# A change to a kernel

A Trainium2 kernel in raw Bass. Each change is traced through the code before it is run; then its result is given, and at the end why.

## The inputs

The reference program's inputs, by name, type and shape:

~~~text
L0_attn_x: float32 [16, 512, 128]
L0_attn_qkv_w: float32 [128, 128]
L0_attn_temp: float32 [16, 1]
L0_attn_out_w: float32 [128, 128]
L0_attn_out_b: float32 [128]
L0_ffn_W1: float32 [4, 128, 512]
L0_ffn_b1: float32 [4, 512]
L0_ffn_W2: float32 [4, 512, 128]
L0_ffn_b2: float32 [4, 128]
L0_ffn_Wg: float32 [128, 4]
L0_ffn_bg: float32 [4]
L1_attn_w_qkv: float32 [128, 384]
L1_attn_w_proj: float32 [128, 128]
L1_attn_b_proj: float32 [128]
L1_ffn_expert_sel: float32 [32, 128]
L1_ffn_keys: float32 [32, 128, 64]
L1_ffn_values: float32 [32, 64, 128]
~~~

## The kernel

This version passes the check below. Parts that the changes do not touch are left out, as marked.

~~~python
from contextlib import ExitStack
import numpy as np
import concourse.bass as bass
from concourse import mybir
ALU = mybir.AluOpType
ACT = mybir.ActivationFunctionType
AXX = mybir.AxisListType.X
F32 = mybir.dt.float32
F32R = mybir.dt.float32r
BF16 = mybir.dt.bfloat16
FP16 = mybir.dt.float16
P = 128
D = 128
BATCH, SEQ = 16, 512
BLK = SEQ // P
TILES = BATCH
PAIRS = TILES // 2
HEADS, HD = 16, 8
E0, FF0 = 4, 512
# ... lines 20 to 28 left out
GROUPS, HPG = 4, 4
VC = 3 * HD + 1
# ... lines 31 to 38 left out
def token_constants():
# ... lines 40 to 46 left out
    for part in range(3):
# ... lines 48 to 50 left out
    small = np.zeros((P, 64), np.float32)
    small[0:4, 0] = small[4:8, 1] = small[8:12, 2] = 1
    small[0, 3] = small[1, 4] = small[2, 5] = 1
# ... lines 54 to 85 left out
def macaron(nc, x_in, w, const, out):
    whole = ExitStack()
    with whole:
        def sem(name):
            return whole.enter_context(nc.semaphore(name))
        def persistent(name, shape, dt=F32):
            return whole.enter_context(nc.sbuf_tensor(name, shape, dt))
        ps = whole.enter_context(nc.psum_tensor("ps", [P, 8, 512], F32))
        x = persistent("x", [P, TILES * BLK, D])
        ident = persistent("ident", [P, P])
        ident_b = persistent("ident_b", [P, P], BF16)
        small = persistent("small", [P, 64])
# ... lines 98 to 101 left out
        router1 = persistent("router1", [P, E1])
# ... lines 103 to 110 left out
        def early_sb(name, shape, dt=F32):
            return early.enter_context(nc.sbuf_tensor(name, shape, dt))
        stage = [early_sb(f"stage{b}", [P, 2048]) for b in range(2)]
        w1_hl = early_sb("w1_hl", [P, 2, E0, FF0], F32R)
        w2_hl = early_sb("w2_hl", [P, 2, FB0, E0 * D], F32R)
        sel_expert = early_sb("sel_expert", [P, E0, P], BF16)
        gate_w = early_sb("gate_w", [P, E0])
        gate_b = early_sb("gate_b", [P, E0])
        bias_m = early_sb("bias_m", [P, 2, 512], BF16)
        ones3 = early_sb("ones3", [P, P], BF16)
# ... lines 121 to 127 left out
        qkv_f = early_sb("qkv_f", [P, 2, P])
        qkvT_hl = early_sb("qkvT_hl", [P, 2, P], F32R)
        out_b0 = early_sb("out_b0", [P, D])
        temp_b = early_sb("temp_b", [P, HEADS])
        temp_ind = early_sb("temp_ind", [P, HEADS])
        head_rows = early_sb("head_rows", [P, P])
        with ExitStack() as once_own:
            bias_f = once_own.enter_context(nc.sbuf_tensor("bias_f", [P, 2, 512], F32))
            bias_p = once_own.enter_context(nc.sbuf_tensor("bias_p", [P, 3, 2, 512], BF16))
            bias_r = once_own.enter_context(nc.sbuf_tensor("bias_r", [P, 2, 2, 512], F32))
        ffn0_own = ExitStack()
        def ffn0_sb(name, shape, dt=F32):
            return ffn0_own.enter_context(nc.sbuf_tensor(name, shape, dt))
# ... lines 141 to 146 left out
        def att0_sb(name, shape, dt=F32):
            return att0_own.enter_context(nc.sbuf_tensor(name, shape, dt))
# ... lines 149 to 165 left out
        def ffn1_memory():
            with ExitStack() as own:
                def sb(name, shape, dt=F32):
                    return own.enter_context(nc.sbuf_tensor(name, shape, dt))
# ... lines 170 to 181 left out
        def late_sb(name, shape, dt=F32):
            return late.enter_context(nc.sbuf_tensor(name, shape, dt))
        w_qk = late_sb("w_qk", [P, 4, 2, P], F32R)
        w_v = late_sb("w_v", [P, P])
        w_o = late_sb("w_o", [P, P])
        out_b1 = late_sb("out_b1", [P, D])
        stack_sel = late_sb("stack_sel", [P, GROUPS, 4, P], F32R)
# ... lines 189 to 192 left out
        ident_r = late_sb("ident_r", [P, P], F32R)
        k_pad = late_sb("k_pad", [P, HEADS, SEQ], F32R)
# ... lines 195 to 197 left out
        shift = late_sb("shift", [P, 2, BLK, P], F32R)
        with ExitStack() as once_own:
            stage_l = [once_own.enter_context(nc.sbuf_tensor(f"stage_l{b}", [P, 2048], F32)) for b in range(2)]
# ... lines 201 to 204 left out
        v_parts = [late_sb(f"v_parts{b}", [P, BLK, HEADS, VC], BF16) for b in range(2)]
        o_sum = late_sb("o_sum", [P, HPG * BLK, HD])
        o_rcp = late_sb("o_rcp", [P, HPG * BLK])
        o_all = late_sb("o_all", [P, BLK, D])
        oT = late_sb("oT", [P, SEQ])
# ... lines 210 to 215 stand in the diff
        def sig(ph, name):
            ph = KIND[ph]
            if (ph, name) not in signals:
                signals[ph, name] = sem(f"{name}_{ph}")
            return signals[ph, name]
        class Chain:
# ... lines 222 to 226 left out
            def step(self, ins):
                self.n += 1
                return ins.then_inc(self.s, 1)
            def settle(self):
                self.eng.wait_ge(self.s, self.t * self.per + self.n)
# ... lines 232 to 234 left out
        def pass_wait(eng, s, value):
            if eng not in passed:
                passed[eng] = sem(f"passed{len(passed)}")
            eng.wait_ge(s, value)
            eng.sem_inc(passed[eng], 1)
# ... lines 240 to 269 left out
        PASS1, PASS2, OB, MISC = 0, 2, 6, 7
# ... lines 271 to 278 left out
        views = w
        staged = [(v, n) for v, n in views["staged"]]
        @block.sync
# ... lines 282 to 309 stand in the diff
                    (out_b1[:], views["out_b1"].partition_broadcast(P)),
                    (cos_t[:], const["cos"]), (sin_t[:], const["sin"])]):
                sp.dma_start(dst, src).then_inc(sig(4, "tables"), 16)
            for n, (v, cols) in enumerate(views["staged_late"]):
                m = n + len(staged)
                sp.dma_start(stage_l[n][:, 0:cols], v).then_inc(w_in, 16)
                sp.wait_ge(w_in, 16 * (m + 1))
            ov = out.rearrange("t (p b) d -> p t b d", p=P)
            with sp.Fori(0, TILES) as t:
                sp.wait_ge(sig(5, "x_done"), (t + TILES) * 4 + 4)
                sp.dma_start(ov[:, bass.ds(t, 1)], xs[:, bass.ds(t, 1)]).then_inc(stored, 16)
            sp.wait_ge(stored, 16 * TILES)
        @block.gpsimd
        def _(pool):
            pool.memset(neg_half[:], -0.5)
            pool.memset(ones3[:], 0.0)
            pool.memset(bias_f[:], 0.0).then_inc(setup, 1)
            for b in range(2):
                last = pool.memset(onehotT[b][:], 0.0)
            last.then_inc(setup, 1)
            def rstd_of(ph):
                def head(t, p):
                    ve = sig(ph, "var_eps")
                    pass_wait(pool, sig(ph, "meanvar"), t + 1)
                    pool.tensor_scalar(var_eps[:], meanvar[:, :, 1], LN_EPS, None, ALU.add).then_inc(ve, 1)
# ... lines 335 to 338 left out
                def step(t, fb, more):
                    if fb == LEAD and more:
                        rstd_of(ph)(t + 1, 0)
                    if fb in POOL_FB:
                        pool.wait_ge(sig(ph, "hi"), t * FB1 + fb + 1)
                        s = fb % RING1
                        pool.tensor_tensor(m["lo"][:, s], m["m32"][:, s], m["hi"][:, s].bitcast(F32),
                                           ALU.subtract).then_inc(sig(ph, "lo_pool"), 1)
# ... lines 347 to 356 left out
            for ph in range(3):
                if ph == 1:
                    for b in range(2):
                        last = pool.memset(pi[b][:], 0.0)
                    last.then_inc(sig(1, "zeroed"), 1)
                with pool.Fori(FIRST[ph], FIRST[ph] + TILES) as t:
                    rstd_of(ph)(t, 0)
                    if ph == 1:
                        pool.wait_ge(sig(1, "xn"), t + 1)
                        xt = x[:, bass.ds(t * BLK, BLK), :]
                        pool.tensor_tensor(xt, xt, out_b0[:].unsqueeze(1).broadcast_to([P, BLK, D]),
                                           ALU.add).then_inc(sig(1, "biased"), 1)
                barrier(pool, ph + 1)
            for ph in (3, 4, 5):
                if ph in FFN1_PH:
                    m = ffn1_mem
                    for b in range(2):
                        last = pool.memset(m["gateT"][b][:], 0.0)
# ... lines 375 to 384 stand in the diff
                        pool.tensor_tensor(xt, xt, out_b1[:].unsqueeze(1).broadcast_to([P, BLK, D]),
                                           ALU.add).then_inc(sig(4, "biased"), 1)
                    def x_low(t, p):
# ... lines 388 to 390 left out
                    def rope_sum(t, a):
# ... lines 392 to 394 left out
                        pool.tensor_tensor(rope[:, 2], rope[:, 0], rope[:, 1],
                                           ALU.add).then_inc(sig(4, "rope_sum"), 1)
# ... lines 397 to 400 left out
                    def value_rest(t, p, i):
                        pool.wait_ge(sig(4, "v_part"), t * 2 + i + 1)
                        parts = v_parts[p][:, :, :, HD * i:HD * i + HD]
# ... lines 404 to 407 left out
                    def step4(t, p, h, more):
# ... lines 409 to 415 left out
                        pool.wait_ge(sig(4, "prob"), t * 2 * HEADS + 2 * h + 2)
# ... lines 417 to 421 left out
                        if h in (7, 8) and more:
                            rope_low(n, q, h - 7)
                        if h in (9, 12) and more:
# ... lines 425 to 435 stand in the diff
                            step4(t, p, h, True)
                    def body4(t, p, more):
                        for h in range(EARLY, HEADS):
# ... lines 439 to 445 left out
        def _(act):
            def copy(o, i):
                return act.activation(o, i, ACT.Copy)
            def transposed(ph, t, p):
                act.wait_ge(sig(ph, "tr"), t + 1)
                copy(xnT[:], wide(TR)).then_inc(sig(ph, "xnT"), 1)
                copy(xnT_hl[p][:, 0, :], wide(TR)).then_inc(sig(ph, "x_hi"), 1)
            def ffn0(ph):
                def hot(t, p):
                    act.wait_ge(sig(ph, "hotT"), t + 1)
                    src = wide(SM, dt=BF16)[0:3 * E0, 512:1024]
                    copy(onehotT[p][0:3 * E0, :], src).then_inc(sig(ph, "onehotT"), 1)
                def head(t, p):
                    transposed(ph, t, p)
                    if ph == 0:
                        act.wait_ge(setup, 2)
                    hot(t, p)
                def body(t, p, more):
                    for fb in range(FB0):
# ... lines 465 to 467 left out
                        copy(g_hi[:, fb, :], g32[:, fb, :]).then_inc(sig(ph, "g_hi"), 1)
# ... lines 469 to 473 left out
            def ffn1(ph):
# ... lines 475 to 482 left out
                def high(t, fb):
                    act.wait_ge(sig(ph, "m"), t * FB1 + fb + 1)
                    copy(m["hi"][:, fb % RING1], m["m32"][:, fb % RING1]).then_inc(sig(ph, "hi"), 1)
                def y_out(t):
                    act.wait_ge(sig(ph, "y"), t + 1)
                    copy(m["yT"][:], wide(Y1)).then_inc(sig(ph, "yT"), 1)
                def step(t, p, fb, more, before=None):
                    act.wait_ge(sig(ph, "h"), t * FB1 + fb + 1)
                    act.activation(m["relu"][:, fb % 4, :], wide(h1_bank[fb]), ACT.Relu)\
                       .then_inc(sig(ph, "relu"), 1)
                    if fb > 0:
                        high(t, fb - 1)
                    elif before is not None:
                        high(before, FB1 - 1)
                    if more and fb == 8:
                        transposed(ph, t + 1, 1 - p)
                    if more and fb == 10:
                        sigmoid(t + 1, 1 - p)
                    if more and fb == 15:
                        gateT(t + 1, 1 - p)
                def head(t, p):
                    transposed(ph, t, p)
                    sigmoid(t, p)
                    act.wait_ge(sig(ph, "zeroed"), 1 + FIRST[ph] // TILES)
# ... lines 507 to 521 left out
            def attention0():
                ph = 1
                def step(t, k, here):
                    if here(0):
                        act.wait_ge(sig(ph, "piT"), t + 1)
                        copy(piT[:], wide(PT)).then_inc(sig(ph, "piT_sb"), 1)
                    if here(1):
                        act.wait_ge(sig(ph, "s_shift"), t + 2)
                        act.activation(sexp[:], sexp[:], ACT.Exp).then_inc(sig(ph, "s_exp"), 1)
                    if here(2):
                        transposed(ph, t + 2, k % 2)
                    if here(0):
                        act.wait_ge(sig(ph, "pi_rows"), t + 1)
                        act.activation(pi_rows[:], wide(PR), ACT.Copy, accum_out=pi_sum[:])\
                           .then_inc(sig(ph, "pi_sum"), 1)
                    if here(2):
                        act.wait_ge(sig(ph, "w"), t + 3)
                        a = (k + 2) % 4
                        act.activation(wsq[a][:], wide(WT), ACT.Square, accum_out=norm2[:])\
                           .then_inc(sig(ph, "wsq"), 1)
                        copy(w32[a][:], wide(WT)).then_inc(sig(ph, "w32"), 1)
                three_deep(act, step)
            def attention1():
                ph = 4
                one_row = small[:, 10:11]
                def queries(t, g, dst, name):
                    act.wait_ge(sig(ph, name), t * GROUPS + g + 1)
                    copy(dst, wide(MISC)).then_inc(sig(ph, name + "_sb"), 1)
                def key_pads(t, g):
# ... lines 551 to 555 left out
                    last.then_inc(sig(ph, "k_pad"), 1)
                def head_a(t, p):
                    act.wait_ge(sig(ph, "tr"), t + 1)
                    copy(xnT[:], wide(MISC)).then_inc(sig(ph, "xnT"), 1)
                    copy(xnT_hl[p][:, 0, :], wide(MISC)).then_inc(sig(ph, "x_hi"), 1)
                def head_b(t, p):
                    act.wait_ge(sig(ph, "v"), t + 1)
                    copy(v32[:], rows4(MISC)).then_inc(sig(ph, "v32"), 1)
                    part(t, p, 0)
                def part(t, p, i):
# ... lines 566 to 570 left out
                    copy(v_parts[p][:, :, :, HD * i:HD * i + HD], src[:].rearrange("p b (h d) -> p b h d", d=HD))\
                        .then_inc(sig(ph, "v_part" if i < 2 else "v_parts"), 1)
                def rope_high(t, p, a):
                    act.wait_ge(sig(ph, "rope_sum"), t * 2 + a + 1)
                    copy(qk_hl[p][:, a, 0], rope[:, 2]).then_inc(sig(ph, "qk_hi"), 1)
                def exps(t, h):
                    s = h % HP
                    for half in range(2):
                        act.wait_ge(sig(ph, "st"), t * 2 * HEADS + 2 * h + half + 1)
# ... lines 580 to 582 left out
                def project(t):
                    act.wait_ge(sig(ph, "oT"), t + 1)
                    copy(oT[:], wide(MISC)).then_inc(sig(ph, "oT_sb"), 1)
# ... lines 586 to 624 left out
                def head(t, p):
# ... lines 626 to 631 left out
                    act.wait_ge(sig(ph, "zeroed"), 1)
# ... lines 633 to 661 left out
        def _(dve):
            def copy(o, i):
                return dve.tensor_copy(o, i)
            def sub(o, a, b):
                return dve.tensor_tensor(o, a, b, ALU.subtract)
            once = Chain(dve, sem("dve_once"), 0)
# ... lines 668 to 674 stand in the diff
                    last = once.step(sub(pieces[1], src, pieces[0].bitcast(F32)))
                once.settle()
                dve.sem_inc(stage_free, 1)
            def flat(ap):
                dims = "abcd"[:len(ap.shape) - 1]
                return ap if len(ap.shape) == 2 else ap.rearrange(f"p {' '.join(dims)} -> p ({' '.join(dims)})")
# ... lines 681 to 684 left out
            def normalise(ph, t, part):
                if part == 0:
# ... lines 687 to 695 left out
                else:
                    dve.wait_ge(sig(ph, "rstd"), t + 1)
                    for b in range(BLK):
                        last = dve.tensor_scalar(xn[:, b, :], x_block(ph, t, b),
                                                 meanvar[:, b, 0:1], rstd[:, b:b + 1],
                                                 ALU.subtract, ALU.mult)
                    last.then_inc(sig(ph, "xn"), 1)
# ... lines 703 to 740 stand in the diff
                def route(t, p):
                    rc.tile(t)
                    dve.wait_ge(sig(ph, "lg"), t + 1)
                    lg = ps[:, SM, 0:BLK * E0].rearrange("p (b e) -> p b e", e=E0)
                    bc = [P, BLK, E0]
                    rc.step(dve.tensor_tensor(logit[:], lg, gate_b[:].unsqueeze(1).broadcast_to(bc), ALU.add))
                    rc.settle()
                    rc.step(dve.tensor_reduce(best[:], logit[:], AXX, ALU.max))
                    rc.settle()
                    rc.step(dve.tensor_tensor(equal[:], logit[:], best[:].unsqueeze(2).broadcast_to(bc),
                                              ALU.is_equal))
                    rc.settle()
                    rc.step(dve.tensor_tensor(equal[:], equal[:], small[:, 6:10].unsqueeze(1).broadcast_to(bc),
                                              ALU.mult))
                    rc.settle()
                    rc.step(dve.tensor_reduce(first[:], equal[:], AXX, ALU.max))
                    rc.settle()
                    rc.step(dve.tensor_tensor(logit[:], equal[:], first[:].unsqueeze(2).broadcast_to(bc),
                                              ALU.is_equal))
                    rc.settle()
                    rc.step(dve.tensor_scalar(half_hot[p][:], logit[:], 0.5, None, ALU.mult))
# ... lines 762 to 765 left out
                    dve.sem_inc(sig(ph, "hot"), 1)
                def masked(t, p, e):
                    dve.wait_ge(sig(ph, "mask"), t * E0 + e + 1)
                    dve.tensor_tensor(x_masked[p][:, e], xnT_hl[p][:].bitcast(F32),
                                      wide(MASK + e % 2).unsqueeze(1).broadcast_to([P, 2, SEQ]),
                                      ALU.mult).then_inc(sig(ph, "x_masked"), 1)
                def g_low(t, fb):
                    dve.wait_ge(sig(ph, "g_hi"), t * FB0 + fb + 1)
                    sub(g_lo[:, fb], g32[:, fb], g_hi[:, fb].bitcast(F32)).then_inc(sig(ph, "g_lo"), 1)
                def add_y(t, p, tb):
                    dve.wait_ge(sig(ph, "y"), t * BLK + tb + 1)
                    xt = x_block(ph, t, tb)
                    for e in range(E0):
                        last = dve.scalar_tensor_tensor(
                            out=xt, in0=ps[:, Y0 + tb % 2, e * D:e * D + D].unsqueeze(1),
                            scalar=half_hot[p][:, tb, e:e + 1],
                            in1=xt, op0=ALU.mult, op1=ALU.add)
                        ac.step(last)
                        ac.settle()
                    dve.sem_inc(sig(ph, "x_done"), 1)
                def head(t, p):
                    if ph == 0:
# ... lines 788 to 797 stand in the diff
                    if more:
                        if ph == 0 and p == 1:
                            dve.wait_ge(x_rest, 16)
# ... lines 801 to 816 left out
            def ffn1(ph):
                m = ffn1_mem
                rc = Chain(dve, sig(ph, "route_steps"), 11)
                def top(t, stage):
                    if stage == 0:
# ... lines 822 to 825 left out
                        dve.sem_inc(sig(ph, "logit"), 1)
# ... lines 827 to 843 left out
                    if stage == 3:
# ... lines 845 to 847 left out
                        dve.sem_inc(sig(ph, "gates"), 1)
# ... lines 849 to 861 left out
                def add_y(t):
                    dve.wait_ge(sig(ph, "y_rows"), t + 1)
                    dve.scalar_tensor_tensor(out=x_tile(ph, t), in0=rows4(TR), scalar=0.5, in1=x_tile(ph, t),
                                             op0=ALU.mult, op1=ALU.add).then_inc(sig(ph, "x_done"), 4)
                def step(t, p, fb, more, before=None):
                    dve.wait_ge(sig(ph, "relu"), t * FB1 + fb + 1)
                    dve.tensor_tensor(m["m32"][:, fb % RING1], m["relu"][:, fb % 4], wide(G1 + fb % 2),
                                      ALU.mult).then_inc(sig(ph, "m"), 1)
                    if fb > 0:
                        low(t, fb - 1)
                    elif before is not None:
                        low(before, FB1 - 1)
                    if more and fb in (LEAD, LEAD + 1):
                        normalise(ph, t + 1, fb - LEAD)
                    if more and fb == 9:
                        x_low(ph, t + 1, 1 - p)
                    if more and fb in (10, 11, 12, 13):
                        top(t + 1, fb - 10)
# ... lines 880 to 897 left out
            def attention0():
# ... lines 899 to 901 left out
                def scaled(t):
# ... lines 903 to 911 left out
                    dve.sem_inc(sig(ph, "norm_ind"), 1)
# ... lines 913 to 920 left out
                def softmax(t, p):
# ... lines 922 to 929 left out
                    dve.sem_inc(sig(ph, "pi"), 1)
# ... lines 931 to 946 left out
                def attended(t, k):
                    dve.wait_ge(sig(ph, "w32"), t + 1)
                    dve.scalar_tensor_tensor(out=outT[:], in0=w32[k][:], scalar=dots[:, 0:1], in1=pi_rows[:],
                                             op0=ALU.mult, op1=ALU.mult).then_inc(sig(ph, "outT"), 1)
                def add_y(t):
                    dve.wait_ge(sig(ph, "biased"), t + 1)
                    dve.wait_ge(sig(ph, "y"), t + 1)
                    dve.tensor_tensor(x_tile(ph, t), x_tile(ph, t), rows4(YA), ALU.add)\
                       .then_inc(sig(ph, "x_done"), 4)
                def step(t, k, here):
                    if here(1):
                        scaled(t + 1)
                    if here(2):
                        normalise(ph, t + 2, 1)
                    if here(1):
                        shifted(t + 1)
                    if here(-1):
                        add_y(t - 1)
                    if here(1):
                        softmax(t + 1, (k + 1) % 2)
                    if here(2):
                        x_low(ph, t + 2, k % 2)
                    if here(0):
                        minus_attn(t, k)
                    if here(3):
                        normalise(ph, t + 3, 0)
                    if here(0):
# ... lines 974 to 979 stand in the diff
                    dve.wait_ge(sig(ph, "qk"), t * 4 + i + 1)
                    if i == 2:
                        dve.wait_ge(sig(ph, "rope_sum"), t * 2 + 1)
                    dve.tensor_tensor(rope[:, i % 2], wide(MISC), (cos_t, sin_t)[i % 2][:],
                                      ALU.mult).then_inc(sig(ph, "qk_read"), 1)
# ... lines 985 to 989 left out
                def minus_max(t, g):
                    dve.wait_ge(sig(ph, "qmax"), (t * GROUPS + g + 1) * 16)
                    to = shift[:, g % 2].rearrange("p b (j r) -> p b j r", r=32)[:, :, :, 3 * HD]
                    dve.tensor_scalar(to, qmax[:, g % 2].rearrange("p j b -> p b j"), -1.0, None,
                                      ALU.mult).then_inc(sig(ph, "shift"), 1)
                def low(t, h):
                    dve.wait_ge(sig(ph, "prob"), t * 2 * HEADS + 2 * h + 1)
                    s, kb = h % HP, slice(0, BLK - POOL_KB)
                    sub(prob_lo[:, s, kb], prob[:, s, kb], prob_hi(s)[:, kb]).then_inc(sig(ph, "lo_dve"), 1)
                def output(t, g):
                    dve.wait_ge(sig(ph, "pv"), (t * GROUPS + g + 1) * HPG)
                    o = ps[:, OB, 0:HPG * BLK * VC].rearrange("p (n c) -> p n c", c=VC)
                    dve.tensor_reduce(o_sum[:], o[:, :, 0:3 * HD].rearrange("p n (k d) -> p n d k", k=3),
                                      AXX, ALU.add)
# ... lines 1004 to 1008 left out
                    last = dve.tensor_tensor(to, src, rcp.unsqueeze(3).broadcast_to([P, HPG, BLK, HD]), ALU.mult)
                    if g == GROUPS - 1:
                        last.then_inc(sig(ph, "o_all"), 1)
# ... lines 1012 to 1017 stand in the diff
                        maxima(t, h // HPG, h % HPG)
                        if h == HPG - 1:
                            minus_max(t, 0)
                    for h in range(EARLY):
                        step(t, p, h, True)
                def add_projected(t):
                    dve.wait_ge(sig(ph, "y"), t + 1)
                    dve.wait_ge(sig(ph, "biased"), t + 1)
                    dve.tensor_tensor(x_tile(ph, t), x_tile(ph, t), rows4(MISC), ALU.add)\
                       .then_inc(sig(ph, "x_done"), 4)
                def step(t, p, h, more, before=None):
                    n = t + 1
                    if h == 1 and more:
# ... lines 1031 to 1041 stand in the diff
                        low(before, HEADS - 1)
                    if h == 6 and more:
                        rotary(n, 1)
                    if ahead < HEADS or more:
                        maxima(t + ahead // HEADS, ahead % HEADS // HPG, ahead % HPG, (2, 3))
                    if h % HPG == 0 and h > 0:
                        output(t, h // HPG - 1)
                    if h == 0 and before is not None:
                        output(before, GROUPS - 1)
                    if h == 2 and before is not None:
                        add_projected(before)
                    if ahead % HPG == HPG - 1 and (ahead < HEADS or more):
                        minus_max(t + ahead // HEADS, ahead % HEADS // HPG)
                def body(t, p, more):
                    for h in range(EARLY, HEADS):
# ... lines 1057 to 1059 left out
                            step(t + 1, 1 - p, h, two_more(t), before=t)
                    else:
                        low(t, HEADS - 1)
                        output(t, GROUPS - 1)
# ... lines 1064 to 1069 stand in the diff
            barrier(dve, 1)
            dve.wait_ge(sig(1, "zeroed"), 1)
            attention0()
            barrier(dve, 2)
            ffn0(2)
# ... lines 1075 to 1090 stand in the diff
            barrier(dve, 6)
        @block.tensor
        def _(pe):
            def three(dst, w_hi, w_lo, x_hi, x_lo, start=True, stop=True):
# ... lines 1095 to 1097 left out
            def transpose_in(ph, t, bank):
                pe.wait_ge(sig(ph, "xn"), t + 1)
                for b in range(BLK):
                    last = pe.transpose(rows4(bank)[:, b], xn[:, b], ident[:])
                last.then_inc(sig(ph, "tr"), 1)
            def route(ph, t, weights, n):
                pe.wait_ge(sig(ph, "xnT"), t + 1)
                for b in range(BLK):
                    dst = ps[:, SM, b * E0:b * E0 + E0] if n == E0 else rows4(SM)[:, b, 0:n]
                    last = pe.matmul(dst, xnT[:, b * P:b * P + P], weights, start=True, stop=True)
                last.then_inc(sig(ph, "lg"), 1)
            def ffn0(ph):
                def hotT(t):
                    pe.wait_ge(sig(ph, "hot"), t + 1)
                    dst = wide(SM, dt=BF16)[0:3 * E0, 512:1024]
# ... lines 1113 to 1115 left out
                def mask(t, p, e):
                    if e == 0:
                        pe.wait_ge(sig(ph, "onehotT"), t + 1)
                    if e >= 2:
                        pe.wait_ge(sig(ph, "x_masked"), t * E0 + e - 1)
                    pe.matmul(wide(MASK + e % 2), sel_expert[:, e], onehotT[p][:], start=True, stop=True)\
                      .then_inc(sig(ph, "mask"), 1)
                def up(t, p, fb):
# ... lines 1124 to 1126 left out
                    pe.matmul(dst, bias_m[:, 0, fb * P:fb * P + P], onehotT[p][:], start=True, stop=False)
                    for e in range(E0):
                        if fb == 0:
                            pe.wait_ge(sig(ph, "x_masked"), t * E0 + e + 1)
                        c = slice(fb * P, fb * P + P)
                        last = three(dst, w1_hl[:, 0, e, c], w1_hl[:, 1, e, c], x_masked[p][:, e, 0],
                                     x_masked[p][:, e, 1], start=False, stop=(e == E0 - 1))
                    last.then_inc(sig(ph, "h"), 1)
                def down(t, tb):
# ... lines 1136 to 1140 left out
                    pe.matmul(dst, ones3[:], bias_m[:, 1], start=True, stop=False)
                    c = slice(tb * P, tb * P + P)
                    for fb in range(FB0):
                        if tb == 0 and fb > 0:
                            pe.wait_ge(sig(ph, "g_lo"), t * FB0 + fb + 1)
                        pe.matmul(dst, g_hi[:, fb, c], w2_hl[:, 0, fb], start=False, stop=False)
                        pe.matmul(dst, g_hi[:, fb, c], w2_hl[:, 1, fb], start=False, stop=False)
                        last = pe.matmul(dst, g_lo[:, fb, c], w2_hl[:, 0, fb], start=False,
# ... lines 1149 to 1167 stand in the diff
                            hotT(n)
                            mask(n, q, 0)
                            mask(n, q, 1)
                        if more and tb == 1:
# ... lines 1172 to 1174 left out
            def ffn1(ph):
                m = ffn1_mem
                def gateT(t, p):
                    pe.wait_ge(sig(ph, "gates"), t + 1)
                    for b in range(BLK):
                        last = pe.transpose(wide(TR, dt=BF16)[0:3 * E1, b * P:b * P + P], m["parts"][:, b],
                                            ident_b[:])
# ... lines 1182 to 1208 left out
                def step(t, p, fb, more, before=None):
                    if before is not None and fb == LEAD - 1:
                        down(before, fb - LEAD + FB1)
                    up(t, p, fb)
                    if fb >= LEAD:
                        down(t, fb - LEAD)
                    elif before is not None and fb < LEAD - 1:
                        down(before, fb - LEAD + FB1)
                    if more and fb == 7:
                        transpose_in(ph, t + 1, TR)
                    if more and fb == 9:
                        route(ph, t + 1, router1[:], E1)
                    if more and fb == 15:
                        gateT(t + 1, 1 - p)
# ... lines 1223 to 1245 left out
                def step(t, k, here):
                    if here(0):
                        pe.wait_ge(sig(ph, "pi"), t + 1)
                        for b in range(BLK):
                            last = pe.transpose(rows4(PT)[:, b], pi[k % 2][:, b], ident[:])
                        last.then_inc(sig(ph, "piT"), 1)
                    if here(1):
                        pe.wait_ge(sig(ph, "norm_ind"), t + 2)
                        for b in range(BLK):
                            last = pe.matmul(ps[:, SC, b * HEADS:b * HEADS + HEADS],
                                             wsq[(k + 1) % 4][:, b * P:b * P + P], norm_ind[:],
                                             start=True, stop=True)
                        last.then_inc(sig(ph, "s"), 1)
                    if here(-1):
                        pe.wait_ge(sig(ph, "outT"), t)
                        for b in range(BLK):
                            last = pe.matmul(rows4(YA)[:, b], outT[:, b * P:b * P + P], qkv_f[:, 1],
                                             start=True, stop=True)
                        last.then_inc(sig(ph, "y"), 1)
                    if here(2):
                        transpose_in(ph, t + 2, TR)
                    if here(0):
                        pe.wait_ge(sig(ph, "piT_sb"), t + 1)
                        pe.matmul(wide(PR), head_rows[:], piT[:], start=True, stop=True)\
                          .then_inc(sig(ph, "pi_rows"), 1)
                    if here(2):
                        pe.wait_ge(sig(ph, "x_lo"), t + 3)
                        xh = xnT_hl[k % 2]
                        three(wide(WT), qkvT_hl[:, 0], qkvT_hl[:, 1], xh[:, 0], xh[:, 1])\
                            .then_inc(sig(ph, "w"), 1)
                three_deep(pe, step)
            def attention1():
# ... lines 1278 to 1304 left out
                def pass2(t, h, half, first=False):
                    if h % HPG == 0 and half == 0:
                        pe.wait_ge(sig(ph, "qsh_sb"), t * GROUPS + h // HPG + 1)
                    for b in (2 * half, 2 * half + 1):
                        if b % 2 == 0 and not first:
                            pe.wait_ge(sig(ph, "prob"), t * 2 * HEADS + 2 * h - 1 + b // 2)
# ... lines 1311 to 1314 left out
                def values(t, h, p):
                    pe.wait_ge(sig(ph, "lo_pool"), t * HEADS + h + 1)
                    pe.wait_ge(sig(ph, "lo_dve"), t * HEADS + h + 1)
# ... lines 1318 to 1320 left out
                    if h == 0:
                        pe.wait_ge(sig(ph, "v_parts"), t + 1)
# ... lines 1323 to 1356 left out
                def shifted(t, g, p):
                    pe.wait_ge(sig(ph, "shift"), t * GROUPS + g + 1)
# ... lines 1359 to 1431 left out
                def step(t, p, h, more, before=None):
                    first = h == 0 and before is None
                    ahead = h + AHEAD
                    scores = ahead < HEADS or more
                    t1, g, j = t + ahead // HEADS, ahead % HEADS // HPG, ahead % HPG
                    pass2(t, h, 0, first)
                    small_work(t, p, h, more, before)
                    if scores:
                        pass1(t1, g, j, (2,))
                    pass2(t, h, 1, first)
                    if scores:
                        pass1(t1, g, j, (3,))
                    if h > 0:
                        values(t, h - 1, p)
                    elif before is not None:
                        values(before, HEADS - 1, 1 - p)
                    pass1_ahead(t, h + 1, more)
                    late_work(t, p, h, more, before)
                def pass1_ahead(t, h, more):
                    ahead = h + AHEAD
# ... lines 1452 to 1459 stand in the diff
                    for i in range(1, 4):
                        bank_read("qk_read", t * 4 + i)
                        head_qk(t, p, i)
                    bank_read("qk_read", t * 4 + 4)
                    for g in range(2):
# ... lines 1465 to 1467 left out
                        bank_read("k_pad", t * GROUPS + g + 1)
# ... lines 1469 to 1478 left out
                def body(t, p, more):
                    for h in range(EARLY, HEADS):
# ... lines 1481 to 1483 left out
                            step(t + 1, 1 - p, h, two_more(t), before=t)
                    else:
                        values(t, HEADS - 1, p)
# ... lines 1487 to 1494 stand in the diff
            barrier(pe, 2)
            ffn0(2)
            barrier(pe, 3)
# ... lines 1498 to 1503 left out
def kernel(**inputs):
# ... lines 1505 to 1508 left out
    qkv = a("L1_attn_w_qkv").reshape(D, 3, HEADS, HD // 2, 2)
    swapped = qkv[..., ::-1]
    w_qk = np.stack([qkv[:, 1], swapped[:, 1], qkv[:, 0], swapped[:, 0]], axis=1).reshape(D, 4 * P)
    data = {
        "x": a("L0_attn_x"), "gate_w": a("L0_ffn_Wg"), "gate_b": a("L0_ffn_bg"),
        "b1": a("L0_ffn_b1"), "b2": a("L0_ffn_b2").reshape(1, E0 * D),
        "W1": a("L0_ffn_W1").transpose(1, 0, 2).reshape(D, E0 * FF0),
# ... lines 1516 to 1532 left out
    const = {k[2:]: v for k, v in d.items() if k.startswith("c_")}
    weights = dict(
        gate_w=d["gate_w"], gate_b=d["gate_b"], b1=d["b1"], b2=d["b2"], router1=d["selT"],
        qkv_w=d["qkv_wT"], out_w=d["out_wT"], out_b0=d["out_b0"], temp=d["temp"],
        w_v=d["w_v"], w_o=d["w_o"], out_b1=d["out_b1"],
        staged=[
# ... lines 1539 to 1550 left out
~~~

## The check

Each version is built for the chip and then run in the instruction-level simulator with its race detector on. The run must end, and the outputs must be finite and agree with the reference within bounds. A version can fail by a data race, a semaphore race, a deadlock, NaN or inf, wrong values, a read of memory that it has not written, or a refusal by the build. The simulator fills memory that was never written with NaN and refuses most reads of bytes that still belong to an earlier tile.

## Change 1, to the kernel above

~~~diff
--- before.py
+++ after.py
@@ -210,6 +210,7 @@
         late.close()
         x_first, x_rest, w_in, stage_free = sem("x_first"), sem("x_rest"), sem("w_in"), sem("stage_free")
         consts, setup = sem("consts"), sem("setup")
+        early_in, bias_in = sem("early_in"), sem("bias_in")
         phase_end = sem("phase_end")
         stored = sem("stored")
         signals = {}
@@ -282,28 +283,31 @@
         def _(sp):
             xv = x_in.rearrange("t (p b) d -> p t b d", p=P)
             xs = x[:, :, :].rearrange("p (t b) d -> p t b d", b=BLK)
-            sp.dma_start(ident[:], const["ident"]).then_inc(consts, 16)
-            sp.dma_start(small[:], const["small"]).then_inc(consts, 16)
             sp.dma_start(xs[:, 0:2], xv[:, 0:2]).then_inc(x_first, 16)
-            sp.dma_start(gate_w[:], views["gate_w"]).then_inc(consts, 16)
-            sp.dma_start(gate_b[:], views["gate_b"].partition_broadcast(P)).then_inc(consts, 16)
+            sp.dma_start(ident[:], const["ident"]).then_inc(early_in, 16)
+            sp.dma_start(small[:], const["small"]).then_inc(early_in, 16)
+            sp.dma_start(gate_w[:], views["gate_w"]).then_inc(early_in, 16)
+            sp.dma_start(gate_b[:], views["gate_b"].partition_broadcast(P)).then_inc(early_in, 16)
+            for n in range(2):
+                sp.dma_start(stage[n][:, 0:staged[n][1]], staged[n][0]).then_inc(w_in, 16)
             sp.wait_ge(setup, 1)
             for part in range(3):
-                sp.dma_start(bias_f[E0 * part:E0 * part + E0, 0, :], views["b1"]).then_inc(consts, 16)
-                sp.dma_start(bias_f[part:part + 1, 1, :], views["b2"]).then_inc(consts, 16)
-            sp.dma_start(router1[:], views["router1"]).then_inc(consts, 16)
-            sp.dma_start(qkv_f[:, 0, :], views["qkv_w"]).then_inc(consts, 16)
-            sp.dma_start(qkv_f[:, 1, :], views["out_w"]).then_inc(consts, 16)
-            sp.dma_start(out_b0[:], views["out_b0"].partition_broadcast(P)).then_inc(consts, 16)
-            sp.dma_start(temp_b[:], views["temp"].partition_broadcast(P)).then_inc(consts, 16)
-            sp.dma_start(head_rows[:], const["head_rows"]).then_inc(consts, 16)
+                sp.dma_start(bias_f[E0 * part:E0 * part + E0, 0, :], views["b1"]).then_inc(bias_in, 16)
+                sp.dma_start(bias_f[part:part + 1, 1, :], views["b2"]).then_inc(bias_in, 16)
+            sp.wait_ge(w_in, 16 * 2)
             for n, (v, cols) in enumerate(staged):
                 if n >= 2:
                     sp.wait_ge(stage_free, n - 1)
-                sp.dma_start(stage[n % 2][:, 0:cols], v).then_inc(w_in, 16)
-                sp.wait_ge(w_in, 16 * (n + 1))
-                if n == 1:
-                    sp.dma_start(xs[:, 2:TILES], xv[:, 2:TILES]).then_inc(x_rest, 16)
+                    sp.dma_start(stage[n % 2][:, 0:cols], v).then_inc(w_in, 16)
+                    if n == 2:
+                        sp.dma_start(xs[:, 2:TILES], xv[:, 2:TILES]).then_inc(x_rest, 16)
+                        sp.dma_start(router1[:], views["router1"]).then_inc(consts, 16)
+                        sp.dma_start(qkv_f[:, 0, :], views["qkv_w"]).then_inc(consts, 16)
+                        sp.dma_start(qkv_f[:, 1, :], views["out_w"]).then_inc(consts, 16)
+                        sp.dma_start(out_b0[:], views["out_b0"].partition_broadcast(P)).then_inc(consts, 16)
+                        sp.dma_start(temp_b[:], views["temp"].partition_broadcast(P)).then_inc(consts, 16)
+                        sp.dma_start(head_rows[:], const["head_rows"]).then_inc(consts, 16)
+                    sp.wait_ge(w_in, 16 * (n + 1))
             sp.wait_ge(phase_end, 4 * 4)
             for n, (dst, src) in enumerate([
                     (w_v[:], views["w_v"]), (w_o[:], views["w_o"]),
@@ -375,10 +379,6 @@
                     last.then_inc(sig(ph, "zeroed"), 1)
                     over_tiles(pool, ph, *low_parts(ph, m))
                 else:
-                    pool.memset(shift[:].bitcast(F32), 0.0)
-                    for b in range(2):
-                        pool.memset(v_parts[b][:, :, :, VC - 1:VC], 1.0)
-                    pool.memset(k_pad[:].bitcast(F32), 0.0).then_inc(sig(4, "zeroed"), 1)
                     def bias(t):
                         pool.wait_ge(sig(4, "xn"), t + 1)
                         xt = x[:, bass.ds(t * BLK, BLK), :]
@@ -425,11 +425,15 @@
                             value_rest(n, q, (h - 9) // 3)
                     def head4(t, p):
                         rstd_of(4)(t, p)
+                        pool.memset(shift[:].bitcast(F32), 0.0)
+                        for b in range(2):
+                            pool.memset(v_parts[b][:, :, :, VC - 1:VC], 1.0)
                         bias(t)
                         x_low(t, p)
                         for a in range(2):
                             rope_sum(t, a)
                             rope_low(t, p, a)
+                        pool.memset(k_pad[:].bitcast(F32), 0.0).then_inc(sig(4, "zeroed"), 1)
                         for i in range(2):
                             value_rest(t, p, i)
                         for h in range(EARLY):
@@ -668,7 +672,7 @@
             def unstage(n, pieces):
                 cols = (staged + list(views["staged_late"]))[n][1]
                 src = (stage[n % 2] if n < len(staged) else stage_l[n - len(staged)])[:, 0:cols]
-                dve.wait_ge(w_in, 16 * (n + 1))
+                dve.wait_ge(w_in, 16 * max(n + 1, 2))
                 last = once.step(copy(pieces[0], src))
                 if len(pieces) == 2:
                     once.settle()
@@ -703,38 +707,37 @@
             def x_low(ph, t, p):
                 dve.wait_ge(sig(ph, "x_hi"), t + 1)
                 sub(xnT_hl[p][:, 1, :], xnT[:], xnT_hl[p][:, 0, :].bitcast(F32)).then_inc(sig(ph, "x_lo"), 1)
-            dve.wait_ge(consts, 16 * 16)
-            dve.wait_ge(setup, 2)
-            resid = bias_f[:]
-            for part in range(3):
-                once.step(copy(bias_p[:, part], resid))
+            def bias_parts():
+                dve.wait_ge(bias_in, 16 * 6)
+                resid = bias_f[:]
+                for part in range(3):
+                    once.step(copy(bias_p[:, part], resid))
+                    once.settle()
+                    if part < 2:
+                        once.step(sub(bias_r[:, part], resid, bias_p[:, part]))
+                        once.settle()
+                        resid = bias_r[:, part]
+                for k in range(2):
+                    once.step(dve.tensor_scalar(bias_r[:, 0, k], bias_p[:, 0, k], small[:, 3 * k:3 * k + 1],
+                                                None, ALU.mult))
+                    once.settle()
+                    once.step(dve.scalar_tensor_tensor(out=bias_r[:, 1, k], in0=bias_p[:, 1, k],
+                                                       scalar=small[:, 3 * k + 1:3 * k + 2],
+                                                       in1=bias_r[:, 0, k], op0=ALU.mult, op1=ALU.add))
+                    once.settle()
+                    once.step(dve.scalar_tensor_tensor(out=bias_m[:, k], in0=bias_p[:, 2, k],
+                                                       scalar=small[:, 3 * k + 2:3 * k + 3],
+                                                       in1=bias_r[:, 1, k], op0=ALU.mult, op1=ALU.add))
+                once.step(dve.tensor_scalar(ones3[:], ones3[:], small[:, 11:12], None, ALU.add))
                 once.settle()
-                if part < 2:
-                    once.step(sub(bias_r[:, part], resid, bias_p[:, part]))
-                    once.settle()
-                    resid = bias_r[:, part]
-            for k in range(2):
-                once.step(dve.tensor_scalar(bias_r[:, 0, k], bias_p[:, 0, k], small[:, 3 * k:3 * k + 1], None,
-                                            ALU.mult))
+                dve.sem_inc(setup, 1)
+            def attention0_weights():
+                dve.wait_ge(consts, 16 * 6)
+                once.step(dve.tensor_tensor(temp_ind[:], temp_b[:], small[:, 16:16 + HEADS], ALU.mult))
+                once.step(copy(qkvT_hl[:, 0], qkv_f[:, 0]))
                 once.settle()
-                once.step(dve.scalar_tensor_tensor(out=bias_r[:, 1, k], in0=bias_p[:, 1, k],
-                                                   scalar=small[:, 3 * k + 1:3 * k + 2],
-                                                   in1=bias_r[:, 0, k], op0=ALU.mult, op1=ALU.add))
+                once.step(sub(qkvT_hl[:, 1], qkv_f[:, 0], qkvT_hl[:, 0].bitcast(F32)))
                 once.settle()
-                once.step(dve.scalar_tensor_tensor(out=bias_m[:, k], in0=bias_p[:, 2, k],
-                                                   scalar=small[:, 3 * k + 2:3 * k + 3],
-                                                   in1=bias_r[:, 1, k], op0=ALU.mult, op1=ALU.add))
-            once.step(dve.tensor_scalar(ones3[:], ones3[:], small[:, 11:12], None, ALU.add))
-            once.step(dve.tensor_tensor(temp_ind[:], temp_b[:], small[:, 16:16 + HEADS], ALU.mult))
-            unstage(0, (flat(sel_expert[:]),))
-            unstage(1, (flat(w1_hl[:, 0]), flat(w1_hl[:, 1])))
-            unstage(2, (flat(w2_hl[:, 0]), flat(w2_hl[:, 1])))
-            once.step(copy(ident_b[:], ident[:]))
-            once.step(copy(qkvT_hl[:, 0], qkv_f[:, 0]))
-            once.settle()
-            once.step(sub(qkvT_hl[:, 1], qkv_f[:, 0], qkvT_hl[:, 0].bitcast(F32)))
-            once.settle()
-            dve.sem_inc(setup, 1)
             def ffn0(ph):
                 rc = Chain(dve, sig(ph, "route_steps"), 8)
                 ac = Chain(dve, sig(ph, "add_steps"), BLK * E0)
@@ -788,10 +791,21 @@
                         dve.wait_ge(x_first, 16)
                     normalise(ph, t, 0)
                     normalise(ph, t, 1)
+                    if ph == 0:
+                        dve.wait_ge(early_in, 16 * 4)
+                        dve.wait_ge(setup, 2)
+                        once.step(copy(ident_b[:], ident[:]))
+                        once.settle()
                     x_low(ph, t, p)
                     route(t, p)
+                    if ph == 0:
+                        unstage(0, (flat(sel_expert[:]),))
+                        bias_parts()
+                        unstage(1, (flat(w1_hl[:, 0]), flat(w1_hl[:, 1])))
                     for e in range(E0):
                         masked(t, p, e)
+                    if ph == 0:
+                        unstage(2, (flat(w2_hl[:, 0]), flat(w2_hl[:, 1])))
                 def body(t, p, more):
                     n, q = t + 1, 1 - p
                     ac.tile(t)
@@ -974,6 +988,17 @@
                         attended(t, k)
                 normalise(ph, 0, 0)
                 three_deep(dve, step)
+            def attention1_weights():
+                dve.wait_ge(sig(4, "tables"), 16 * 5)
+                unstage(6, (flat(stack_sel[:]),))
+                qk_stage = stage_l[1][:, 0:4 * P].rearrange("p (a b) -> p a b", a=4)
+                dve.wait_ge(w_in, 16 * 8)
+                once.step(copy(w_qk[:, :, 0], qk_stage))
+                once.settle()
+                once.step(sub(w_qk[:, :, 1], qk_stage, w_qk[:, :, 0].bitcast(F32)))
+                once.step(copy(ident_r[:], ident[:]))
+                once.settle()
+                dve.sem_inc(sig(4, "weights"), 1)
             def attention1():
                 ph = 4
                 def rotary(t, i):
@@ -1012,6 +1037,7 @@
                 def head(t, p):
                     normalise(ph, t, 0)
                     normalise(ph, t, 1)
+                    attention1_weights()
                     for i in range(4):
                         rotary(t, i)
                     for h in range(AHEAD):
@@ -1031,11 +1057,11 @@
                         normalise(ph, n, 0)
                     if h == 2 and more:
                         normalise(ph, n, 1)
-                    if h in (6, 7, 8) and more:
-                        rotary(n, {6: 0, 7: 2, 8: 3}[h])
                     ahead = h + AHEAD
                     if ahead < HEADS or more:
                         maxima(t + ahead // HEADS, ahead % HEADS // HPG, ahead % HPG, (0, 1))
+                    if h in (6, 7, 8) and more:
+                        rotary(n, {6: 0, 7: 2, 8: 3}[h])
                     if h >= 1:
                         low(t, h - 1)
                     elif before is not None:
@@ -1064,6 +1090,7 @@
                         add_projected(t)
                 over_tiles(dve, ph, head, body)
             ffn0(0)
+            attention0_weights()
             unstage(3, (flat(sel_gate[:]),))
             unstage(4, (keys_hl[:, 0], keys_hl[:, 1]))
             unstage(5, (flat(vals_hl[:, 0]), flat(vals_hl[:, 1])))
@@ -1075,16 +1102,6 @@
             barrier(dve, 3)
             ffn1(3)
             barrier(dve, 4)
-            dve.wait_ge(sig(4, "tables"), 16 * 5)
-            unstage(6, (flat(stack_sel[:]),))
-            qk_stage = stage_l[1][:, 0:4 * P].rearrange("p (a b) -> p a b", a=4)
-            dve.wait_ge(w_in, 16 * 8)
-            once.step(copy(w_qk[:, :, 0], qk_stage))
-            once.settle()
-            once.step(sub(w_qk[:, :, 1], qk_stage, w_qk[:, :, 0].bitcast(F32)))
-            once.step(copy(ident_r[:], ident[:]))
-            once.settle()
-            dve.sem_inc(sig(4, "weights"), 1)
             attention1()
             barrier(dve, 5)
             ffn1(5)
@@ -1149,19 +1166,28 @@
                                          stop=(fb == FB0 - 1))
                     last.then_inc(sig(ph, "y"), 1)
                 def head(t, p):
+                    if ph == 0:
+                        pe.wait_ge(early_in, 16 * 4)
                     transpose_in(ph, t, TR)
                     route(ph, t, gate_w[:], E0)
                     hotT(t)
+                    if ph == 0:
+                        pe.wait_ge(stage_free, 1)
                     for e in range(E0):
                         mask(t, p, e)
                 def body(t, p, more):
                     n, q = t + 1, 1 - p
+                    if ph == 0:
+                        pe.wait_ge(setup, 3)
+                        pe.wait_ge(stage_free, 2)
                     for fb in range(FB0):
                         up(t, p, fb)
                         if more and fb == 1:
                             transpose_in(ph, n, TR)
                         if more and fb == 3:
                             route(ph, n, gate_w[:], E0)
+                    if ph == 0:
+                        pe.wait_ge(stage_free, 3)
                     for tb in range(BLK):
                         down(t, tb)
                         if more and tb == 0:
@@ -1452,8 +1478,8 @@
                     if ahead < HEADS or more:
                         pass1(t + ahead // HEADS, ahead % HEADS // HPG, ahead % HPG, (0, 1))
                 def head(t, p):
+                    transpose_in(ph, t, MISC)
                     pe.wait_ge(sig(ph, "weights"), 1)
-                    transpose_in(ph, t, MISC)
                     head_v(t, p)
                     bank_read("v_part", 2 * t + 1)
                     head_qk(t, p, 0)
@@ -1487,8 +1513,6 @@
                         attended(t)
                         project(t)
                 over_tiles(pe, ph, head, body)
-            pe.wait_ge(consts, 16 * 16)
-            pe.wait_ge(setup, 3)
             ffn0(0)
             barrier(pe, 1)
             attention0()
~~~

### Trace

1. The hunks in order.
- New semaphores `early_in` and `bias_in`.
- Sync: `ident`, `small`, `gate_w`, `gate_b` count on `early_in`. The first two stage loads come early on `w_in`, and six bias loads count on `bias_in`. `x_rest` and six `consts` loads move behind staged load 2.
- Pool, phase 4: the memsets of `shift`, `v_parts` and `k_pad` move from before the head into `head4`.
- `unstage` waits for `16 * max(n + 1, 2)`.
- DVE prologue: it becomes `bias_parts` and `attention0_weights`.
- DVE `ffn0` head: gains `early_in`, `setup`, the `ident_b` copy, `unstage(0..2)` and `bias_parts`.
- DVE `attention1_weights`: now a function, called in the phase-4 head after both `normalise` parts.
- DVE phase-4 step: `rotary` moves behind `maxima(..., (0, 1))`.
- DVE tail: `attention0_weights` follows `ffn0(0)`, and the inline phase-4 weight block goes.
- PE: `early_in`, `stage_free` and `setup` waits enter `ffn0`. `transpose_in` precedes the `weights` wait in phase 4, and the `consts` and `setup` waits before `ffn0(0)` go.

2. Stage semaphore. Loads 0 and 1 are both in flight on `w_in`. Could a wait for 16 be met by a mixture of their increments? `unstage(0)` and `unstage(1)` both wait for 16 * 2 = 32, and sync also waits for 32. The Trainium skill's DMA page says that two DMAs in flight on one semaphore mix their partial counts, and that only the full amount means everything landed. 32 is the full amount for both. Load 2 is issued after that and waits `stage_free >= 1`; then `w_in` must reach 48. Load 3 waits `stage_free >= 2`, which follows `unstage(1)`, so `stage[1]` is free. The count closes.

3. Other counts. `early_in` has four loads and its waits ask for 64. `bias_in` has 3 * 2 = 6 loads, and `bias_parts` waits for 96. `consts` now has `router1`, two halves of `qkv_f`, `out_b0`, `temp_b` and `head_rows`: six, and `consts, 16 * 6` matches. `setup` gets two increments from Pool and one from DVE at the end of `bias_parts`, so PE's `setup >= 3` means `bias_m` and `ones3` are ready.

4. Phase 0 order. DVE normalises tile 0 on `x_first`, then waits `early_in` and `setup >= 2`, and copies `ident_b` with a settle. PE waits `early_in` before `transpose_in` reads `ident`, and `gate_w` is covered by the same wait. `hotT` waits `hot`, which follows the `ident_b` copy. `mask` needs `sel_expert`: PE waits `stage_free >= 1`. Does PE wait for something DVE supplies only later? `unstage(0)` comes after `route`, and `route` needs only `lg`, which PE has issued already. `bias_parts` needs the bias loads, which need `setup >= 1` from Pool. `unstage(1)` needs nothing from PE. `masked` needs `mask`, which PE issues after `stage_free >= 1`; for e >= 2 PE waits `x_masked`, which DVE gives in turn. `unstage(2)` then waits for load 2, issued at `stage_free >= 1`. No cycle appears.

5. Reused memory in phase 0. `bias_f`, `bias_p` and `bias_r` leave their stack before `ffn0_own` allocates, so FFN tensors may lie on them. `bias_parts` now runs after `route` has written `logit`, `equal` and `half_hot`. Do those lie on the bias buffers? Their allocations are in parts left out, so this stays undecided. `masked` follows `bias_parts`, whose last step settles.

6. Phase 1 inputs. `attention0_weights` waits for all six `consts` loads and DVE then goes on to `barrier(dve, 1)`. Pool's read of `out_b0` in phase 1 comes after `barrier(pool, 1)`, so that load is ordered.

7. Phase 4, memsets. `shift` is cleared and the last column of `v_parts` is set to 1.0 after `rstd_of(4)`. DVE writes `shift` in `minus_max` after `qmax`, which depends on scores from `k_pad`. ACT waits `zeroed`, and the `k_pad` memset carrying that signal comes later on Pool than the `shift` memset. ACT's `part(t, p, 0)` writes columns 0 to 7 and the memset writes column 24, which are disjoint elements. For Pool to reach the `k_pad` memset it needs `rope_sum` and `rope_low`, and hence ACT's `rope_high`. Whether ACT issues `rope_high` before its `zeroed` wait is in lines 626 to 631, left out. No finding rests on it.

8. Phase 4, PE. `transpose_in(ph, t, MISC)` reads `xn` and `ident`, loaded in phase 0. `head_v` comes after `weights >= 1`, so `w_v`, `w_qk` and `stack_sel` are covered. The `cos_t` and `sin_t` reads in `rotary` follow `attention1_weights` on DVE, which waits `tables >= 80`.

9. Phase 4, Pool. Of the five loads on `tables`, `out_b1` is read by another engine: `pool.tensor_tensor(xt, xt, out_b1[:]...)` in `bias`. Which wait orders that read after the load? `bias` has one wait: `pool.wait_ge(sig(4, "xn"), t + 1)`. In the old code DVE executed `dve.wait_ge(sig(4, "tables"), 16 * 5)` before `attention1()`, so every phase-4 `xn` increment implied that `out_b1` had landed. In the new code the head runs `normalise(ph, t, 0)`, `normalise(ph, t, 1)` and only then `attention1_weights()`. The increment `last.then_inc(sig(ph, "xn"), 1)` for t = 0 is therefore issued before DVE looks at `tables`.

10. Can another path order it? `head4` runs `rstd_of(4)` (`meanvar` from DVE's part 0, also before the tables wait), then two kinds of memset, which wait for nothing, then `bias(0)`. `rope_sum`, which depends on DVE after the tables wait, comes only after `bias` and `x_low`. The phase-4 barrier does not help: sync issues the loads after `sp.wait_ge(phase_end, 4 * 4)`, once the engines have finished phase 3. A Pool engine past that barrier knows nothing of a DMA started behind it. The Trainium skill's DMA page makes the completion semaphore the ordering an author has, and no chain from `tables` reaches Pool before this read.

11. Consequence. The DMA write of `out_b1` and Pool's read at t = 0 are unordered in every schedule. The memsets of `shift` and `v_parts` only add delay and give no order. With an unlucky timing the values would be those of an older tenant of that memory, but the missing edge is there whatever the timing.

12. Remaining hunk. `rotary` behind `maxima(..., (0, 1))` on DVE: PE issues those scores in `pass1_ahead` of an earlier step, before the `small_work` of this one. DVE now follows PE's order, and no cycle shows.

13. Weighing. The semaphore counts and phase-0 waits close. The overlay in step 5 and ACT's order in step 7 rest on unseen lines. The unordered read of `out_b1` by Pool rests on printed lines and holds on every schedule. The race detector should report a data race between the `out_b1` load and Pool's bias add in the phase-4 head.

Verdict before the run: it fails with a data race (chance of passing: 5 in 100).

### Result

The version failed with a data race.

~~~text
RaceCondition: Single-core race (core 0)
READ(out_b1) without proper synchronization with prior op WRITE(out_b1) that updates tables_4 to 48, but this READ only waited on tables_4 >= 0. The prior op is SDMA packets on HWDGE queue of SP (qSPDynamicHW) engines 0,1,2,3,4,5,6,7,8,9,10,11,12,13,14,15 (#26 on engine 0).
Prior Instruction I-89 :  SP DMACopy out=[dt.float32@out_b1_set:[[128, 128], [1, 128]]] in=[dt.float32@in_out_b1_set:[[0, 128], [1, 128]]] queue=qSPDynamicHW mode=Copy oob_is_err=True cce_op=AluOpType.bypass single_packet=False ant_dge_precooked=True  update:S[tables_4]+=16
Current Instruction I-303 :  PL TensorTensor wait:S[xn_4]>=1 out=[dt.float32@x_set:[[8192, 128], [1, 512]]] in=[dt.float32@x_set:[[8192, 128], [1, 512]], dt.float32@out_b1_set:[[128, 128], [0, 4], [1, 128]]] op=AluOpType.add  update:S[biased_4]++1
~~~

## Trying a fix

Steps 9 and 10 found this: Pool's I-303 reads `out_b1` having waited only on `xn_4` >= 1, while I-89 takes `tables_4` to 48. A repair can give Pool its own wait for all five loads, 80; this leaves DVE's early `normalise` in place.

~~~diff
--- before.py
+++ after.py
@@ -429,4 +429,5 @@
                         for b in range(2):
                             pool.memset(v_parts[b][:, :, :, VC - 1:VC], 1.0)
+                        pool.wait_ge(sig(4, "tables"), 16 * 5)
                         bias(t)
                         x_low(t, p)
~~~

The wait asks for 16 * 5 = 80, the full count of the five loads, and Pool's later bias adds follow it in its queue. Sync issues those loads after `phase_end` reaches 16 and needs nothing from Pool's phase-4 head, so no cycle arises. The remaining risk is a fault hidden behind this one: ACT's unseen order around `zeroed`, or memory shared with `stage_l` or the bias buffers. Those rest on left-out lines, so a pass is likely, not certain. Chance of passing: 85 in 100.

The patched version passed the check.

The pass confirms that Pool's own wait for 80 orders the read of `out_b1`; it was not run on a chip. The patch cures the fault and keeps DVE's early `normalise` and the later `attention1_weights()`. It gives up only that Pool could start `bias(0)` before all five loads land, where it needs just `out_b1`. Waiting on DVE before the last step of `normalise` would also do, at the cost of part of the change.

## Why change 1 failed

The deciding rule comes from the Trainium skill's DMA page: a DMA's data has landed once its full completion count has been waited for, by the reader or by something that orders the reader; here nothing else ordered Pool's read. Before the change DVE made that wait ahead of `attention1()`, so the `xn` signal carried the order to Pool.

The same gap exists on a chip, where Pool could add old bytes to `x`. No chip run shows it (not run), and how often the load would win is unknown.

The trace in hindsight. The forecast was right, with the real cause. Steps 9 and 10 decided it, and both hold. The passing patched version answers the doubts of steps 5 and 7 for the check, since it keeps the moved `bias_parts` and the moved `k_pad` memset. Both had rested on left-out lines, as did the meaning of the barrier in step 10.

To carry over. When a wait for a DMA semaphore is moved later on one engine, list every buffer that semaphore covers and every other engine that reads one of them through a signal now issued before the wait.
